# A change to a kernel

A Trainium2 kernel in raw Bass. Each change is traced through the code before it is run; then its result is given, and at the end why.

## The inputs

From the reference program:

~~~python
kernel_name = 'mk_gnn_resnorm_d4_gnn_r32_164f5d'
~~~

The reference program's inputs, by name, type and shape:

~~~text
x: float32 [3125, 256]
src: int32 [53125]
dst: int32 [53125]
edge_attr_4: float32 [53125, 4]
L0_gnn_mlp_w: float32 [5, 512, 256]
L0_gnn_mlp_b: float32 [5, 256]
L0_gnn_ew1: float32 [5, 1, 128]
L0_gnn_ew2: float32 [5, 3, 128]
L0_gnn_bn_g: float32 [5, 256]
L0_gnn_bn_b: float32 [5, 256]
L1_gnn_W: float32 [256, 256]
L1_gnn_b: float32 [256]
L2_gnn_W1: float32 [256, 256]
L2_gnn_b1: float32 [256]
L2_gnn_W2: float32 [256, 256]
L2_gnn_b2: float32 [256]
L3_gnn_W: float32 [256, 256]
L3_gnn_b: float32 [256]
~~~

## The kernel

This version passes the check below. Parts that the changes do not touch are left out, as marked.

~~~python
import concourse.bass as bass
from concourse import mybir
from contextlib import ExitStack
P = 128
N = 3125
F = 256
E = 53125
LAYERS = 5
EPS = 1e-5
NB = -(-N // P)
NR = NB * P
TAIL = N - (NB - 1) * P
CH = 7
CW = 448
NPAD = CH * CW
LASTW = N - (CH - 1) * CW
SUBS = 4
SW = CW // SUBS
GB = 5
NG = NB // GB
GW = GB * P
GSLOT = [1, 1, 1, 0, 1]
CF = NB * CW
EC = -(-E // P)
ELAST = E - (P - 1) * EC
# ... lines 26 to 31 stand in the diff
KW = 3
NK = KW * NW
COPIES = 8
FLD = 5
ROWE = P * FLD
CPR = 1 + EC + 4
GAP = CPR * P - EC * P - WD
# ... lines 39 to 41 left out
CSTEP = CW // (WD * GWIN)
STEPS = CH * CSTEP
HC = NB * WD
START1, START2, START16 = 1, 2, 16
S_BN = 256.0
S_LN = 2048.0
S_TAB = 4096.0
# ... lines 49 to 51 left out
class Steps:
    def __init__(self, eng, sem):
        self.eng, self.sem, self.n = eng, sem, 0
    def __call__(self, ins):
        ins.then_inc(self.sem, 1)
        self.n = self.n + 1
        self.eng.wait_ge(self.sem, self.n)
def build(nc, x, src, dst, attr, mlp_w, mlp_b, ew1, ew2, bn_g, bn_b, w_1, b_1, w_21, b_21, w_22, b_22,
# ... lines 60 to 65 left out
    def flat(ap, offset, dims):
        return bass.AP(ap.tensor, offset, dims)
    ctx = ExitStack()
    with ctx:
        def sb(name, shape, dt):
            return ctx.enter_context(nc.sbuf_tensor(name, shape, dt))
        def sem(name):
            return ctx.enter_context(nc.semaphore(name))
# ... lines 74 to 76 left out
        table = dram("edge_table", (COPIES * CPR, ROWE), f32)
# ... lines 78 to 89 left out
        def cut(base, at, n, dt=f32):
# ... lines 91 to 106 left out
        att = cut(work, 0, 4 * EC).rearrange("p (e k) -> p e k", k=4)
        tab = cut(work, 1664, FLD * EC).rearrange("p (e k) -> p e k", k=FLD)
        sent = cut(work, 3744, GAP * FLD).rearrange("p (e k) -> p e k", k=FLD)
        hring = cut(work, 6864, HB * EB * P // 2, f16).rearrange("p (s c) -> p s c", c=P)
        sel = [cut(work, 7888 + SB * NB * i, SB * NB) for i in range(2)]
        dinvs = cut(work, 8688, EC)
# ... lines 113 to 138 left out
        parts = cut(work, 0, 6400, f16).rearrange("p (t b f) -> p t b f", t=2, f=F)
# ... lines 140 to 146 left out
        xgrp = [cut(work, 8960, GB * F),
# ... lines 148 to 165 left out
        fcol = sb("fcol", [P, 3, LAYERS, 2], f32)
        ewt = sb("ewt", [12, F], f32)
# ... lines 168 to 171 left out
        ln_st = sb("ln_st", [P, GB, 6], f32)
        ln_mv = sb("ln_mv", [P, GB, 2], f32)
        ln_r = sb("ln_r", [P, 2, GB], f32)
# ... lines 175 to 179 left out
        lin_h = [bank(4)[:, 0:CW], bank(5)[:, 0:CW]]
        lin_s = lin.rearrange("p (s f) -> p s f", f=F)
        turn_ps = [bank(6 + t)[0:SW, 0:GW // 2].bitcast(f16) for t in range(2)]
# ... lines 183 to 194 stand in the diff
             "rows_loaded dve_step pool_step es_zeroed vec_step pad_step settled es_free adj_turned adj_turned_out turn_even turn_odd").split()]
        def settle(eng):
            eng.sem_inc(settled, 1)
        class Build:
            def __init__(self, way):
                self.gathered = sem(f"gathered_{way}")
                self.turned = sem(f"turned_{way}")
                self.turned_used = sem(f"turned_used_{way}")
                self.ring_ready = sem(f"ring_ready_{way}")
                self.ring_used = sem(f"ring_used_{way}")
                self.sums_done = sem(f"sums_done_{way}")
                self.win_kept = sem(f"win_kept_{way}")
                self.sums_kept = sem(f"sums_kept_{way}")
                self.es_stored = sem(f"es_stored_{way}")
        fast, slow = Build("fast"), Build("slow")
        (parts_hi, parts_lo, agg_evac, spmm_done, lin_done, lin_evac, hT_even, hT_odd, w_loaded, bc_loaded,
         es_loaded, raw_stored, stats_done, var_ready, std_ready, bn_ready, grp_even, grp_odd, norm_done,
         turned_grp, hT_stored, xT_done, fcol_loaded, x_even, x_odd, op_loaded, eye_added, y_ready, x_stored,
         wt_done, wt_kept, bias_loaded, xr_even, xr_odd, xr2_loaded, ln_var, ln_std, pad_set, ln_rows) = [sem(n) for n in (
             "parts_hi parts_lo agg_evac spmm_done lin_done lin_evac hT_even hT_odd w_loaded bc_loaded "
             "es_loaded raw_stored stats_done var_ready std_ready bn_ready grp_even grp_odd norm_done "
             "turned_grp hT_stored xT_done fcol_loaded x_even x_odd op_loaded eye_added y_ready x_stored "
             "wt_done wt_kept bias_loaded xr_even xr_odd xr2_loaded ln_var ln_std pad_set ln_rows").split()]
        turn_stored, x_loaded = [turn_even, turn_odd], [x_even, x_odd]
# ... lines 219 to 221 left out
        def _(pool):
            nc.gpsimd.iota(iot_i, pattern=[[1, HC]], base=0, channel_multiplier=0).then_inc(consts_i, 1)
            nc.gpsimd.iota(pidx_i[:, :], pattern=[[0, 1]], base=0, channel_multiplier=1).then_inc(consts_i, 1)
            nc.gpsimd.memset(zeros, 0.0).then_inc(zeros_set, 1)
            def gather(b, base):
                for h in range(2):
                    for k in range(KW):
                        nc.gpsimd.indirect_dma_start(
                            win[h][0:NWH[h], k * ROWE:(k + 1) * ROWE], None, table,
# ... lines 231 to 237 stand in the diff
            with pool.If(general):
                pool.wait_ge(es_zeroed, 16 * CH)
                with pool.Fori(0, ROUNDS) as r:
                    pool.wait_ge(idx_ready, r + 2)
                    settle(pool)
                    gather(slow, r)
                    with pool.Fori(0, CH) as c:
                        pool.wait_ge(slow.sums_kept, START1 + (r * CH + c + 1))
                        pool.dma_start(edge_sum[:, ds(c * CW, CW)], es_out[0:12, :],
                                       accum_op=ALU.add).then_inc(slow.es_stored, 16)
                        pool.wait_ge(slow.es_stored, 16 * (r * CH + c + 1))
# ... lines 249 to 254 stand in the diff
            def eyes(c, j, t):
                if t == 0:
                    at = [(0, 0, P), (P, 0, P), (2 * P, 0, P), (3 * P, 0, CW - 3 * P)]
                    bs = [7 * j, 7 * j + 1, 7 * j + 2, 7 * j + 3]
                else:
                    at = [(0, 64, 64), (64, 0, P), (192, 0, P), (320, 0, P)]
                    bs = [7 * j + 3, 7 * j + 4, 7 * j + 5, 7 * j + 6]
                pool.wait_ge(op_loaded, 16 * (CH + c + 1))
                for b, (a, p0, w) in zip(bs, at):
                    last = eye(c, b, a, p0, w)
                last.then_inc(eye_added, 1)
            with pool.Fori(0, CH // 2) as j:
# ... lines 267 to 270 left out
        def _(sp):
            sp.wait_ge(padded, 1)
            full = (P - 1) * EC
            sp.dma_start(src_i[0:P - 1, :], src[0:full].rearrange("(p e) -> p e", e=EC)).then_inc(edges_loaded, 16)
            sp.dma_start(dst_i[0:P - 1, :], dst[0:full].rearrange("(p e) -> p e", e=EC)).then_inc(edges_loaded, 16)
            sp.dma_start(src_i[P - 1:P, 0:ELAST], src[full:E].rearrange("(p e) -> p e", p=1)).then_inc(edges_loaded, 16)
            sp.dma_start(dst_i[P - 1:P, 0:ELAST], dst[full:E].rearrange("(p e) -> p e", p=1)).then_inc(edges_loaded, 16)
            sp.wait_ge(padded, 2)
            sp.dma_start(att[0:P - 1, :, :], attr[0:full, :].rearrange("(p e) k -> p e k", e=EC)).then_inc(attr_loaded, 16)
            sp.dma_start(att[P - 1:P, 0:ELAST, :], attr[full:E, :].rearrange("(p e) k -> p e k", p=1)).then_inc(attr_loaded, 16)
            sp.wait_ge(zeros_set, 1)
            sp.wait_ge(fields_done, 1)
            sp.dma_start(slo_row, slo_h).then_inc(slo_stored, 16)
            sp.wait_ge(slo_stored, 16)
            q = P * EC // 4
            for i in range(4):
                sp.dma_start(slo_bc[:, i * q:(i + 1) * q], flat(slo_row, i * q, [[0, P], [1, q]])).then_inc(slo_loaded, 16)
            zh = zeros.bitcast(f16).rearrange("p (b n) -> p b n", b=NB)
            zf = zeros[:, 0:F]
            sp.dma_start(adj_dram[:, NPAD:NR].rearrange("(b p) n -> p b n", p=P), zh[:, :, 0:NR - NPAD]).then_inc(zero_stored, 16)
            sp.dma_start(rawT[:, :, NPAD:NR].rearrange("h p n -> p h n"),
                         zf[:, 0:128].rearrange("p (h n) -> p h n", h=2)).then_inc(zero_stored, 16)
            sp.dma_start(adjT_dram[NPAD:NR, :].rearrange("r (x c) -> (r x) c", x=2),
                         zeros.bitcast(f16)).then_inc(zero_stored, 16)
            for t in xs[1:]:
                sp.dma_start(t[NPAD:NR, :], zf[0:NR - NPAD, :]).then_inc(zero_stored, 16)
            sp.dma_start(fcol[:, 0, :, :], mlp_b.rearrange("l (h p) -> p (l h)", p=P), allow_slow_non_contiguous=True).then_inc(fcol_loaded, 16)
            sp.dma_start(fcol[:, 1, :, :], bn_g.rearrange("l (h p) -> p (l h)", p=P), allow_slow_non_contiguous=True).then_inc(fcol_loaded, 16)
            sp.dma_start(fcol[:, 2, :, :], bn_b.rearrange("l (h p) -> p (l h)", p=P), allow_slow_non_contiguous=True).then_inc(fcol_loaded, 16)
# ... lines 300 to 313 stand in the diff
            for c in range(CH):
                sp.wait_ge(fast.sums_kept, START1 + c + 1)
                sp.dma_start(edge_sum[:, c * CW:(c + 1) * CW], es_out[0:12, :]).then_inc(fast.es_stored, 16)
# ... lines 317 to 320 left out
            with sp.If(general):
                sp.wait_ge(fast.es_stored, START16 + 16 * CH)
                sp.wait_ge(zeros_set, 2)
                for c in range(CH):
                    sp.dma_start(edge_sum[:, c * CW:(c + 1) * CW], es_out[0:12, :]).then_inc(es_zeroed, 16)
# ... lines 326 to 335 left out
            sp.wait_ge(zero_stored, 16 * 6)
            for g in range(NG):
                if g >= 2:
                    sp.wait_ge(turned_grp, g - 1)
                    sp.wait_ge(parts_hi, g - 1)
                    sp.wait_ge(parts_lo, g - 1)
# ... lines 342 to 344 left out
                else:
                    sp.wait_ge(pad_set, 1)
                    sp.dma_start(v[:, 0:GB - 1, :], x[g * GW:(NB - 1) * P, :].rearrange("(b p) f -> p b f", p=P)).then_inc(grp_loaded[0], 16)
                    sp.dma_start(v[0:TAIL, GB - 1, :], x[(NB - 1) * P:N, :]).then_inc(grp_loaded[0], 16)
                if g >= 1:
                    sp.wait_ge(xT_done, g)
                    sp.dma_start(hT[:, :, (g - 1) * GW:g * GW].rearrange("h p n -> p h n"),
                                 xgrp[0].rearrange("p (h n) -> p h n", h=2)).then_inc(hT_stored, 16)
            sp.wait_ge(xT_done, NG)
            sp.dma_start(hT[:, :, (NG - 1) * GW:NR].rearrange("h p n -> p h n"),
                         xgrp[0].rearrange("p (h n) -> p h n", h=2)).then_inc(hT_stored, 16)
            def load_weights(l):
                sp.wait_ge(lin_done, START1 + CH * l + 1)
                sp.dma_start(wl, mlp_w[ds(l, 1), :, :].rearrange("l (k p) n -> p (l k) n", p=P)).then_inc(w_loaded, 16)
                for i in range(3):
                    sp.dma_start(ewt[4 * i:4 * i + 3, P:F], ew2[ds(l, 1), :, :].rearrange("l k n -> (l k) n")).then_inc(w_loaded, 16)
# ... lines 361 to 370 left out
            def chunk(l, c, t, j, first):
                g = CH * l + c
                sp.wait_ge(agg_evac, START2 + 2 * g + 2)
                sp.dma_start(bc, flat(dinv_row, c * CW, [[0, P], [1, CW]])).then_inc(bc_loaded, 16)
                sp.wait_ge(spmm_done, START2 + 2 * g)
                sp.dma_start(es[0:12, :], edge_sum[:, ds(c * CW, CW)]).then_inc(es_loaded, 16)
                sp.wait_ge(lin_done, START1 + g)
# ... lines 378 to 383 left out
            def products(l):
# ... lines 385 to 387 left out
                sp.wait_ge(parts_lo, NG * (l + 1))
                sp.wait_ge(parts_hi, NG * (l + 1))
# ... lines 390 to 424 left out
            sp.dma_start(nrow[:, 2, :], dout_row[0:NPAD].rearrange("(s p) -> p s", p=SW), allow_slow_non_contiguous=True).then_inc(rows_loaded, 16)
            sp.dma_start(nrow[:, 3, :], dinv2_row[0:NPAD].rearrange("(s p) -> p s", p=SW), allow_slow_non_contiguous=True).then_inc(rows_loaded, 16)
            products(LAST)
            sp.wait_ge(stats_done, START1 + CH * LAYERS)
            def load_x_group(g):
                v = xgrp[g % 2].rearrange("p (b f) -> p b f", f=F)
                if g < NG - 1:
                    sp.dma_start(v, x[g * GW:(g + 1) * GW, :].rearrange("(b p) f -> p b f", p=P)).then_inc(x_loaded[g % 2], 16)
                else:
                    sp.wait_ge(pad_set, 2)
                    sp.dma_start(v[:, 0:GB - 1, :], x[g * GW:(NB - 1) * P, :].rearrange("(b p) f -> p b f", p=P)).then_inc(x_loaded[g % 2], 16)
                    sp.dma_start(v[0:TAIL, GB - 1, :], x[(NB - 1) * P:N, :]).then_inc(x_loaded[g % 2], 16)
            for g in range(2):
                load_raw_group(LAST, g)
                load_x_group(g)
# ... lines 440 to 451 stand in the diff
                             xs[ph][g * GW:(g + 1) * GW, :].rearrange("(b p) f -> p b f", p=P)).then_inc(grp_loaded[GSLOT[g]], 16)
            def rows_cut(ph, g):
                sp.wait_ge(parts_hi, NG * (LAYERS + ph) + g + 1)
                sp.wait_ge(parts_lo, NG * (LAYERS + ph) + g + 1)
            def load_operator(ph, c):
                sp.wait_ge(spmm_done, START2 + 2 * (CH * (LAYERS + ph) + c) + 2)
# ... lines 458 to 460 left out
                settle(sp)
            for ph, (w, b) in enumerate(((w_1, b_1), (w_21, b_21), (w_22, b_22), (w_3, b_3))):
                base = CH * (LAYERS + ph)
                if ph:
                    sp.wait_ge(x_stored, 16 * (NG + CH * ph))
# ... lines 466 to 474 stand in the diff
                def load_x(c, t, ph=ph):
# ... lines 476 to 482 stand in the diff
                    elif isinstance(c, int) and c == CH - 1:
                        at = c * CW + (SUBS - 1) * SW
                        sp.dma_start(out[c * CW:at, :].rearrange("(s p) f -> p s f", p=SW), v[:, 0:SUBS - 1, :]).then_inc(x_stored, 16)
                        sp.dma_start(out[at:N, :], v[0:N - at, SUBS - 1, :]).then_inc(x_stored, 16)
                    else:
# ... lines 488 to 494 stand in the diff
                        sp.wait_ge(x_stored, 16 * (NG + CH * ph) + 16 * c)
                    if not (isinstance(c, int) and c == CH - 1):
# ... lines 497 to 506 left out
                with sp.Fori(0, CH // 2 - 1) as j:
# ... lines 508 to 521 left out
        def _(act):
            act.wait_ge(consts, 1)
            act.wait_ge(slo_loaded, 64)
            q = P * EC // 4
            quarters = [slo_bc[:, i * q:(i + 1) * q] for i in range(2)]
            for v in quarters:
                nc.scalar.activation(v, v, ACT.Abs, bias=pidx_neg[:, 0:1]).then_inc(act_step, 1)
            for i, v in enumerate(quarters):
                act.wait_ge(act_step, i + 1)
# ... lines 531 to 534 left out
            def last_block(w, u):
                nc.scalar.activation(dist[:, u, :], iot[:, 1:P + 1], ACT.Abs,
                                     bias=slom_neg[:, ds(w + (KW - 1) * NW, 1)]).then_inc(dist_ready, 1)
                act.wait_ge(dist_ready, w + 1)
                nc.scalar.activation(ring1[:, KW * u + KW - 1, :], dist[:, u, :], ACT.Relu,
                                     bias=ones_f[:, 0:1], scale=-1.0).then_inc(onehot_act, 1)
            act.wait_ge(keys_ready, 1)
            act.wait_ge(fast.turned, START1 + FLD)
            for u in range(GWIN):
                last_block(u, u)
            with act.Fori(0, CH) as c:
# ... lines 546 to 555 left out
                nc.scalar.activation(es_out[0:12, :], bank(4)[0:12, 0:CW], ACT.Copy).then_inc(fast.sums_kept, 1)
            def high(dst_part, src_rows, scale):
                return nc.scalar.activation(dst_part, src_rows, ACT.Identity, scale=scale)
            for g in range(NG):
# ... lines 560 to 563 left out
                last.then_inc(parts_hi, 1)
                act.wait_ge(turned_grp, g + 1)
                act.wait_ge(hT_stored, 16 * g)
                nc.scalar.activation(xgrp[0], ptr[g % 2], ACT.Copy).then_inc(xT_done, 1)
            def lin_out(l, c):
                g = CH * l + c
                act.wait_ge(lin_done, START1 + g + 2)
                act.wait_ge(raw_stored, START16 + 16 * g)
                act.wait_ge(stats_done, START1 + g)
# ... lines 573 to 576 left out
            def turn_out(l, k):
                for m in range(TURNS):
                    n, slot = (l * (CH - 1) + k) * TURNS + m, m % 2
                    act.wait_ge(adj_turned, n + 1)
                    act.wait_ge(turn_stored[slot], START16 + 16 * ((l * (CH - 1) + k) * (TURNS // 2) + m // 2))
                    nc.scalar.activation(turn[slot][0:SW, :], turn_ps[slot], ACT.Copy).then_inc(adj_turned_out, 1)
                    act.wait_ge(adj_turned_out, 2 + n + 1)
# ... lines 584 to 588 left out
            def chunks_out(l, turning):
                if turning:
                    act.wait_ge(parts_hi, NG * (l + 1))
                    act.wait_ge(parts_lo, NG * (l + 1))
# ... lines 593 to 607 left out
            def turned_high(l, g):
# ... lines 609 to 612 left out
                last.then_inc(parts_hi, 1)
# ... lines 614 to 628 left out
            act.wait_ge(var_ready, LAYERS)
            nc.scalar.activation(bnsc[:, 1, :], bnsc[:, 0, :], ACT.Sqrt).then_inc(std_ready, 1)
            act.wait_ge(bn_ready, LAYERS)
# ... lines 632 to 635 left out
            for g in range(NG):
# ... lines 637 to 639 left out
                act.wait_ge(ln_rows, g + 1)
                for b in range(GB):
                    last = high(parts[:, 0, g * GB + b, :], xgrp[g % 2][:, b * F:(b + 1) * F], S_LN)
                last.then_inc(parts_hi, 1)
            def rows_high(ph, g):
# ... lines 645 to 651 left out
                last.then_inc(parts_hi, 1)
            ln_n = NG
            for ph in range(4):
# ... lines 655 to 658 left out
                def agg_out(c, ph=ph, scale=scale):
                    g = CH * (LAYERS + ph) + c
                    act.wait_ge(lin_done, START1 + g + 1)
# ... lines 662 to 682 left out
        def _(dve):
            V = nc.vector
            link = Steps(dve, dve_step)
            for b in (fast, slow):
                dve.sem_inc(b.ring_used, GWIN)
                dve.sem_inc(b.win_kept, GWIN)
                dve.sem_inc(b.sums_kept, START1)
                dve.sem_inc(b.sums_done, CSTEP)
                dve.sem_inc(b.turned, START1)
            dve.sem_inc(fast.es_stored, START16)
            dve.sem_inc(es_free, START1)
            dve.sem_inc(hist_used, HB)
            dve.sem_inc(adj_turned_out, 2)
            dve.sem_inc(turn_even, START16)
            dve.sem_inc(turn_odd, START16)
            dve.sem_inc(sel_used, 2)
            dve.sem_inc(agg_evac, START2 + 2)
            dve.sem_inc(lin_done, START1 + 1)
            dve.sem_inc(spmm_done, START2)
            dve.sem_inc(lin_evac, START2)
            dve.sem_inc(raw_stored, START16)
            dve.sem_inc(stats_done, START1)
            V.memset(src_i, 0)
            V.memset(dst_i, 4095).then_inc(padded, 1)
            V.memset(att.rearrange("p e k -> p (e k)"), 0.0).then_inc(padded, 1)
# ... lines 708 to 713 left out
            dve.wait_ge(consts_i, 2)
# ... lines 715 to 718 left out
            V.tensor_scalar(ident_h[:, :], iot[:, 0:P], pidx[:, 0:1], None, ALU.is_equal).then_inc(consts, 1)
            dve.wait_ge(edges_loaded, 16 * 4)
# ... lines 721 to 724 left out
            V.tensor_copy(slo_h, slo_i).then_inc(fields_done, 1)
# ... lines 726 to 739 left out
            dve.wait_ge(hist_used, HB + EC // EB + 1)
# ... lines 741 to 746 left out
            V.scalar_tensor_tensor(tab[:, :, 0], src_i, 4096.0, dst_i, ALU.mult, ALU.add)
            dve.wait_ge(slo_loaded, 64)
            q = P * EC // 4
# ... lines 750 to 754 left out
            link(V.tensor_tensor(degs[:, 3, :, :], degs[:, 2, :, :], degs[:, 2, :, :], ALU.mult))
            link(V.tensor_tensor(degs[:, 3, :, :], degs[:, 3, :, :], degs[:, 0, :, :], ALU.mult))
            link(V.tensor_scalar(degs[:, 3, :, :], degs[:, 3, :, :], -0.5, 1.5, ALU.mult, ALU.add))
            link(V.tensor_tensor(degs[:, 3, :, :], degs[:, 3, :, :], degs[:, 2, :, :], ALU.mult))
            link(V.tensor_tensor(degs[:, 1, :, :], degs[:, 3, :, :], degs[:, 4, :, :], ALU.mult))
            V.tensor_scalar(degs[:, 5, :, :], degs[:, 1, :, :], 1.0 / S_BN, None, ALU.mult).then_inc(deg_done, 1)
            V.tensor_scalar(scl[:, :, :], degs[:, 1, :, :], S_BN, None, ALU.mult)
            link(V.tensor_scalar(degs[:, 2, 0, :], degs[:, 1, 0, :], S_TAB, None, ALU.mult))
            link(V.tensor_copy(dtab[:, 0, :], degs[:, 2, 0, :]))
# ... lines 764 to 770 stand in the diff
                    v = sel[t].rearrange("p (e b) -> p e b", b=NB)
                    dve.wait_ge(sel_ready, 2 * i + t + 1)
                    link(V.tensor_tensor(v, bank(6 + t)[:, 0:SB * NB].rearrange("p (e b) -> p e b", b=NB),
# ... lines 774 to 783 stand in the diff
            link(V.tensor_tensor(cmp_h, iot[:, 0:NW].unsqueeze(2).broadcast_to((P, NW, 26)),
                                 dwl_h.unsqueeze(1).broadcast_to((P, NW, 26)), ALU.is_gt))
            V.tensor_reduce(part, cmp_h, AX.X, ALU.add).then_inc(part_ready, 1)
# ... lines 787 to 790 left out
            V.tensor_scalar(starts[:, :, 1], starts[:, :, 0], COPIES - 1, None, ALU.bitwise_and)
            link(V.tensor_scalar(starts[:, :, 2], starts[:, :, 0], 3, None, ALU.logical_shift_right))
            link(V.scalar_tensor_tensor(starts[:, :, 3], starts[:, :, 1], float(CPR), starts[:, :, 2], ALU.mult, ALU.add))
# ... lines 794 to 797 left out
            def split(b, r, f):
                val = bank(2 * (f % 2), 2).rearrange("p (k w) -> p k w", w=2 * P)[:, 0:KW, 0:NW]
                v = [v3[:, :, 4 * a + f - 1].rearrange("p (k w) -> p k w", w=NW) for a in range(3)]
                q1, q2 = (x.rearrange("p (k w) -> p k w", w=NW) for x in (rest1, rest2))
                dve.wait_ge(b.turned, START1 + FLD * r + f + 1)
                link(V.tensor_copy(v[0], val))
                link(V.tensor_tensor(q1, val, v[0], ALU.subtract))
                dve.sem_inc(b.turned_used, 1)
                link(V.tensor_copy(v[1], q1))
                link(V.tensor_tensor(q2, q1, v[1], ALU.subtract))
                link(V.tensor_copy(v[2], q2))
            def fields(b, r):
                dve.wait_ge(b.turned, START1 + FLD * r + 1)
                k3 = [x.rearrange("p (k w) -> p k w", w=NW) for x in (key_i, fa_i, mask)]
                link(V.tensor_copy(k3[0], bank(0, 2).rearrange("p (k w) -> p k w", w=2 * P)[:, 0:KW, 0:NW]))
                dve.sem_inc(b.turned_used, 1)
# ... lines 814 to 816 left out
                link(V.tensor_scalar(fa_i, key_i, WD - 1, None, ALU.bitwise_and))
                V.scalar_tensor_tensor(key2, fb_i, float(WD), fa_i, ALU.mult, ALU.add)
                link(V.scalar_tensor_tensor(dlom, fa_i, 1.0, mask, ALU.add, ALU.mult))
                link(V.tensor_scalar(fb_i, key_i, 12, P - 1, ALU.logical_shift_right, ALU.bitwise_and))
                link(V.scalar_tensor_tensor(slom, fb_i, 1.0, mask, ALU.add, ALU.mult))
            def one_hots(b, r, w0, step, s):
                dve.wait_ge(b.sums_done, r * STEPS + step + 1)
                d4 = dlom.rearrange("p (k w) -> p k w", w=NW)[:, :, ds(w0, GWIN)]
                V.tensor_tensor(ringd[:, ds(s, 1), :, :, :].rearrange("p s k w c -> p (s k) w c"), d4.unsqueeze(3).broadcast_to((P, KW, GWIN, WD)),
                                iot[:, 1:WD + 1].unsqueeze(1).unsqueeze(1).broadcast_to((P, KW, GWIN, WD)), ALU.is_equal)
                for u in range(GWIN):
                    dve.wait_ge(b.ring_used, r * NW + w0 + u + 1)
                    for k in range(KW):
                        at = ds(w0 + (k * NW + u), 1)
                        if b is slow or k < KW - 1:
                            V.tensor_scalar(ring1[:, KW * u + k, :], iot[:, 1:P + 1], slom[:, at], None, ALU.is_equal)
# ... lines 833 to 839 stand in the diff
            dve.wait_ge(captured, 1)
            V.memset(slom_neg[:, NK:NK + GWIN], 0.0)
            link(V.tensor_scalar(slom_neg[:, 0:NK], slom, -1.0, None, ALU.mult))
            dve.sem_inc(keys_ready, 1)
            for f in range(1, FLD):
                split(fast, 0, f)
            round_steps = link.n - n0 - 1
            with dve.Fori(0, CH) as c:
                with dve.Fori(0, CSTEP) as s:
# ... lines 849 to 851 left out
            link(V.tensor_scalar(flag[:, :], flag_f[:, 1:2], -1.0, 1.0, ALU.mult, ALU.add))
            dve.sem_inc(flag_ready, 1)
            dve.wait_ge(fast.win_kept, GWIN + NW)
            general = dve.value_load(flag[0:1, 0:1], min_val=0, max_val=1)
            n0 = link.n
            with dve.If(general):
# ... lines 858 to 860 left out
                dve.sem_inc(zeros_set, 1)
# ... lines 862 to 868 left out
                with dve.Fori(0, ROUNDS) as r:
                    link.n = n1 + r * (round_steps + 1)
                    dve.wait_ge(slow.turned, START1 + FLD * r)
                    link(V.tensor_scalar(idx[:, :], idx[:, :], float(KW), None, ALU.add))
                    dve.sem_inc(idx_ready, 1)
# ... lines 874 to 877 left out
                    with dve.Fori(0, CH) as c:
# ... lines 879 to 887 left out
                        dve.wait_ge(es_free, START1 + r * CH + c)
                        V.tensor_copy(es_out[0:12, :], bank(4)[0:12, 0:CW]).then_inc(slow.sums_kept, 1)
# ... lines 890 to 893 left out
            dve.sem_inc(built, 1)
            pad_link = Steps(dve, pad_step)
            def low(part_lo, rows, scale, part_hi):
                return V.scalar_tensor_tensor(part_lo, rows, scale, part_hi, ALU.mult, ALU.subtract)
            for g in range(NG):
                if g == NG - 1:
                    dve.wait_ge(turned_grp, g - 1)
                    dve.wait_ge(parts_hi, g - 1)
                    dve.wait_ge(parts_lo, g - 1)
                    pad_link(V.memset(rbuf[0][:, (GB - 1) * F:GB * F], 0.0))
                    dve.sem_inc(pad_set, 1)
                dve.wait_ge(parts_hi, g + 1)
# ... lines 906 to 908 left out
                last.then_inc(parts_lo, 1)
            def agg_out(l, c, t):
                g = CH * l + c
                dve.wait_ge(bc_loaded, 16 * (g + 1))
                dve.wait_ge(lin_done, START1 + g + 1)
                for h in range(2):
                    dve.wait_ge(spmm_done, START2 + 2 * g + h + 1)
                    V.tensor_tensor(agg[:, h, :], acc[t][h], bc, ALU.mult).then_inc(agg_evac, 1)
# ... lines 917 to 921 left out
            def norm_factors(l, steps):
# ... lines 923 to 927 left out
                dve.sem_inc(var_ready, 1)
# ... lines 929 to 933 left out
                dve.sem_inc(bn_ready, 1)
            def row_sums(c):
                V.tensor_reduce(dop[:, ds(c, 1), :].rearrange("p c b -> p (c b)"), adj_chunk(c), AX.X, ALU.add).then_inc(dout_part, 1)
            def layer(l, degrees=False):
# ... lines 938 to 947 left out
                dve.wait_ge(stats_done, START1 + CH * l + CH)
# ... lines 949 to 952 left out
            def groups_low(l):
                for g in range(NG):
                    dve.wait_ge(parts_hi, NG * (l + 1) + g + 1)
# ... lines 956 to 958 left out
                    last.then_inc(parts_lo, 1)
# ... lines 960 to 970 left out
            def layer_norm(v, rows, nb, n):
# ... lines 972 to 974 left out
                settle(dve)
# ... lines 976 to 980 left out
                dve.sem_inc(ln_var, 1)
                dve.wait_ge(ln_std, n)
                for b in range(nb):
                    last = V.tensor_scalar(v[:, b, :], v[:, b, :], ln_mv[0:rows, b, 0:1], ln_r[0:rows, 1, b:b + 1],
                                           ALU.subtract, ALU.mult)
                link(last)
            for g in range(NG):
# ... lines 988 to 993 stand in the diff
                dve.wait_ge(x_loaded[g % 2], 16 * (g // 2 + 1) + 16 * (g == NG - 1))
# ... lines 995 to 1007 stand in the diff
            link(V.reciprocal(nrow[:, 0, :], nrow[:, 0, :]))
            link(V.tensor_tensor(nrow[:, 0, :], nrow[:, 0, :], nrow[:, 1, :], ALU.mult))
            def rows_low(ph, g):
                dve.wait_ge(parts_hi, NG * (LAYERS + ph) + g + 1)
                for b in range(GB):
                    n = g * GB + b
                    last = low(parts[:, 1, n, :], rbuf[GSLOT[g]][:, b * F:(b + 1) * F],
                               scl[:, 1, n:n + 1] if ph < 3 else S_LN, parts[:, 0, n, :])
                last.then_inc(parts_lo, 1)
            ln_n = NG
            for ph in range(4):
# ... lines 1019 to 1022 left out
                if ph == 3:
                    dve.wait_ge(wt_done, 1)
                    link(V.tensor_copy(wd.rearrange("p h n -> p (h n)"), bank(6)))
                    dve.sem_inc(wt_kept, 1)
                row_bias = bias[0:SW, :]
                def rows_out(c, t, j, ph=ph):
# ... lines 1029 to 1037 left out
                    dve.wait_ge(lin_done, START1 + g + 2)
# ... lines 1039 to 1046 left out
                    dve.sem_inc(lin_evac, 2)
# ... lines 1048 to 1054 left out
                    dve.sem_inc(y_ready, 1)
                per = [2 + 5, 2, 3 + 5, 2 + 5][ph]
                n0 = link.n
# ... lines 1058 to 1069 left out
        def _(pe):
            T = nc.tensor
            pe.wait_ge(consts, 1)
# ... lines 1073 to 1086 left out
            with pe.Fori(0, EC // (2 * SB)) as i:
                for t in range(2):
                    pe.wait_ge(sel_used, 2 * i + t + 1)
                    for k in range(SB):
                        for a in range(2):
                            last = T.matmul(bank(6 + t)[:, NB * k:NB * (k + 1)],
                                            cols[:, :, ds(i * (2 * SB) + t * SB + k, 1)].rearrange("q p e -> q (p e)"),
# ... lines 1094 to 1098 left out
            def turn_fields(b, r):
                pe.wait_ge(b.gathered, 16 * 2 * KW * (r + 1))
                pe.wait_ge(b.win_kept, GWIN + NW * r)
                for f in range(FLD):
                    if f >= 2:
                        pe.wait_ge(b.turned_used, FLD * r + f - 1)
                    to = bank(2 * (f % 2), 2).rearrange("p (k w) -> p k w", w=2 * P)
                    for k in range(KW):
                        for h in range(2):
                            rows = win[h][0:NWH[h], k * ROWE:(k + 1) * ROWE].rearrange("w (e f) -> w e f", f=FLD)[:, :, f]
                            last = T.transpose(to[:, k, h * P:h * P + NWH[h]], rows, ident[0:NWH[h], 0:NWH[h]])
# ... lines 1110 to 1117 stand in the diff
                            pe.wait_ge(b.ring_ready, r * NW + w0 + u + 1)
                            if b is fast:
                                pe.wait_ge(onehot_act, w0 + u + 1)
                            pe.wait_ge(b.win_kept, r * NW + w0 + u + 1)
                            for k in range(KW):
# ... lines 1123 to 1128 stand in the diff
                                                v3[:, ds(w0 + (k * NW + u), 1), :].rearrange("p e c -> p (e c)"),
                                                ringd[:, s, k, u, :],
                                                start=(k == 0), stop=(k == KW - 1))
# ... lines 1132 to 1138 left out
            with pe.If(general):
                with pe.Fori(0, ROUNDS) as r:
# ... lines 1141 to 1161 left out
            def turn_batch(l, k, m):
                pe.wait_ge(adj_turned_out, (l * (CH - 1) + k) * TURNS + m + 1)
# ... lines 1164 to 1169 left out
                last.then_inc(adj_turned, 1)
# ... lines 1171 to 1194 left out
            def first_product(g, k0, layer=None, turn_group=None):
# ... lines 1196 to 1200 left out
                for k in range(NG):
                    pe.wait_ge(parts_hi, k0 + k + 1)
                    pe.wait_ge(parts_lo, k0 + k + 1)
# ... lines 1204 to 1288 left out
~~~

## The check

Each version is built for the chip and then run in the instruction-level simulator with its race detector on. The run must end, and the outputs must be finite and agree with the reference within bounds. A version can fail by a data race, a semaphore race, a deadlock, NaN or inf, wrong values, a read of memory that it has not written, or a refusal by the build. The simulator fills memory that was never written with NaN and refuses most reads of bytes that still belong to an earlier tile.

## Change 1, to the kernel above

~~~diff
--- before.py
+++ after.py
@@ -26,6 +26,8 @@
 EB = 8
 HB = 4
 SB = 16
+HALF1 = 7
+EH = 2 * SB * HALF1
 WD = 16
 NW = NPAD // WD
 NWH = [P, NW - P]
@@ -183,12 +185,12 @@
         ptr = [bank(2 + 3 * t, 3)[:, 0:GB * F] for t in range(2)]
         def adj_chunk(c):
             return adj[:, ds(c * CF, CF)].rearrange("p (b n) -> p b n", n=CW)
-        (consts_i, consts, zeros_set, padded, attr_loaded, act_step, dist_ready, onehot_act, keys_ready, zero_stored, edges_loaded, fields_done, slo_stored, slo_loaded,
+        (consts_i, consts, zeros_set, padded, attr_loaded, act_step, dist_ready, onehot_act, keys_ready, table_step, zero_stored, edges_loaded, fields_done, slo_stored, slo_loaded,
          hist_ready, hist_used, deg_done, root_in, root_out, onehot_t, tab_ready, sel_ready, sel_used,
          table_done, table_stored, part_ready, starts_ready, idx_ready, rows_stored,
          built, flag_ready, captured, cap_summed, adj_stored, adj_restored, dout_part, dout_ready, dout_stored,
          rows_loaded, dve_step, pool_step, es_zeroed, vec_step, pad_step, settled, es_free, adj_turned, adj_turned_out, turn_even, turn_odd) = [sem(n) for n in (
-             "consts_i consts zeros_set padded attr_loaded act_step dist_ready onehot_act keys_ready zero_stored edges_loaded fields_done slo_stored slo_loaded "
+             "consts_i consts zeros_set padded attr_loaded act_step dist_ready onehot_act keys_ready table_step zero_stored edges_loaded fields_done slo_stored slo_loaded "
              "hist_ready hist_used deg_done root_in root_out onehot_t tab_ready sel_ready sel_used "
              "table_done table_stored part_ready starts_ready idx_ready rows_stored "
              "built flag_ready captured cap_summed adj_stored adj_restored dout_part dout_ready dout_stored "
@@ -231,7 +233,7 @@
                             bass.IndirectOffsetOnAxis(ap=idx[0:NWH[h], h * KW + k:h * KW + k + 1], axis=0),
                         ).then_inc(b.gathered, 16)
             pool.wait_ge(idx_ready, 1)
-            pool.wait_ge(table_stored, 16 * (2 * COPIES + 1))
+            pool.wait_ge(table_stored, 16 * (3 * COPIES + 1))
             gather(fast, 0)
             pool.wait_ge(flag_ready, 1)
             general = pool.value_load(flag[0:1, 0:1], min_val=0, max_val=1)
@@ -249,6 +251,14 @@
                         pool.sem_inc(es_free, 1)
             with pool.Else():
                 pool.nop()
+            for g in range(NG):
+                pool.wait_ge(parts_hi, NG * LAYERS + g + 1)
+                pool.wait_ge(ln_rows, g + 1)
+                for b in range(GB):
+                    n = g * GB + b
+                    last = nc.gpsimd.scalar_tensor_tensor(parts[:, 1, n, :], xgrp[g % 2][:, b * F:(b + 1) * F], S_LN,
+                                                          parts[:, 0, n, :], ALU.mult, ALU.subtract)
+                last.then_inc(parts_lo, 1)
             def eye(c, b, at, p0, w):
                 v = adj_chunk(c)[:, ds(b, 1), at:at + w].rearrange("p b n -> p (b n)")
                 return nc.gpsimd.tensor_tensor(v, v, ident_h[:, p0:p0 + w], ALU.add)
@@ -300,14 +310,17 @@
             sp.wait_ge(deg_done, 1)
             for t, row in enumerate((dinv_row, dinv2_row)):
                 sp.dma_start(row.rearrange("(b p) -> p b", p=P), degs[:, 5, t, :], allow_slow_non_contiguous=True).then_inc(rows_stored, 16)
-            sp.wait_ge(table_done, 1)
+            sp.dma_start(table[0:1, :], sent[0:1, 0:P, :].rearrange("p e k -> p (e k)")).then_inc(table_stored, 16)
             for j in range(COPIES):
-                at = (j * CPR * P + P - WD * j) * FLD
-                sp.dma_start(flat(table, at, [[EC * FLD, P], [1, EC * FLD]]),
-                             tab.rearrange("p e k -> p (e k)")).then_inc(table_stored, 16)
-                sp.dma_start(flat(table, at + P * EC * FLD, [[GAP * FLD, 1], [1, GAP * FLD]]),
+                at = (j * CPR * P + P - WD * j + P * EC) * FLD
+                sp.dma_start(flat(table, at, [[GAP * FLD, 1], [1, GAP * FLD]]),
                              sent[0:1, :, :].rearrange("p e k -> p (e k)")).then_inc(table_stored, 16)
-            sp.dma_start(table[0:1, :], sent[0:1, 0:P, :].rearrange("p e k -> p (e k)")).then_inc(table_stored, 16)
+            for half, (lo, hi) in enumerate(((0, EH), (EH, EC))):
+                sp.wait_ge(table_done, half + 1)
+                for j in range(COPIES):
+                    at = (j * CPR * P + P - WD * j + lo) * FLD
+                    sp.dma_start(flat(table, at, [[EC * FLD, P], [1, (hi - lo) * FLD]]),
+                                 tab[:, lo:hi, :].rearrange("p e k -> p (e k)")).then_inc(table_stored, 16)
             def store_adj(c, done):
                 sp.dma_start(adj_dram[:, c * CW:(c + 1) * CW].rearrange("(b p) n -> p b n", p=P),
                              adj_chunk(c)).then_inc(done, 16)
@@ -440,12 +453,13 @@
             for g in range(NG):
                 if g + 2 < NG:
                     load_raw_group(LAST, g + 2)
-                sp.wait_ge(y_ready, g + 1)
-                sp.wait_ge(parts_hi, NG * LAYERS + g + 1)
+                sp.wait_ge(ln_rows, g + 1)
                 sp.dma_start(xs[0][g * GW:(g + 1) * GW, :].rearrange("(b p) f -> p b f", p=P),
                              xgrp[g % 2].rearrange("p (b f) -> p b f", f=F)).then_inc(x_stored, 16)
                 sp.wait_ge(x_stored, 16 * (g + 1))
                 if g + 2 < NG:
+                    sp.wait_ge(parts_hi, NG * LAYERS + g + 1)
+                    sp.wait_ge(parts_lo, NG * LAYERS + g + 1)
                     load_x_group(g + 2)
             def load_rows(ph, g):
                 sp.dma_start(rbuf[GSLOT[g]].rearrange("p (b f) -> p b f", f=F),
@@ -466,9 +480,11 @@
                     load_rows(ph, 3)
                     rows_cut(ph, 2)
                     load_rows(ph, 4)
+                else:
+                    rows_cut(ph, NG - 1)
                 sp.wait_ge(lin_done, START1 + base + 1)
                 if ph:
-                    sp.wait_ge(y_ready, NG + CH * ph)
+                    sp.wait_ge(y_ready, CH * ph)
                 sp.dma_start(wt if ph == 3 else wd, w.rearrange("(h p) n -> p h n", p=P)).then_inc(bias_loaded, 16)
                 sp.dma_start(bias[0:SW, :], flat(b, 0, [[0, SW], [1, F]])).then_inc(bias_loaded, 16)
                 rows_cut(ph, NG - 1)
@@ -476,7 +492,7 @@
                     sp.dma_start(rbuf[t][0:SW, 0:SUBS * F].rearrange("p (s f) -> p s f", f=F),
                                  xs[ph][ds(c * CW, CW), :].rearrange("(s p) f -> p s f", p=SW)).then_inc(xr_loaded[t], 16)
                 def store_y(c, t, ph=ph, base=base):
-                    sp.wait_ge(y_ready, NG + CH * ph + c + 1)
+                    sp.wait_ge(y_ready, CH * ph + c + 1)
                     v = rbuf[t][0:SW, 0:SUBS * F].rearrange("p (s f) -> p s f", f=F)
                     if ph < 3:
                         sp.dma_start(xs[ph + 1][ds(c * CW, CW), :].rearrange("(s p) f -> p s f", p=SW), v).then_inc(x_stored, 16)
@@ -488,7 +504,7 @@
                         sp.dma_start(out[ds(c * CW, CW), :].rearrange("(s p) f -> p s f", p=SW), v).then_inc(x_stored, 16)
                 def dense(c, t, first, ph=ph, base=base):
                     if ph == 2:
-                        sp.wait_ge(y_ready, NG + CH * ph + c)
+                        sp.wait_ge(y_ready, CH * ph + c)
                         sp.dma_start(xr2[0:SW, :, :], xs[1][ds(c * CW, CW), :].rearrange("(s p) f -> p s f", p=SW)).then_inc(xr2_loaded, 16)
                     if not first:
                         store_y(c - 1, 1 - t)
@@ -764,7 +780,7 @@
             V.tensor_tensor(dtab[:, 1, :], degs[:, 2, 0, :], dtab[:, 0, :], ALU.subtract).then_inc(tab_ready, 1)
             link(hi_onehot(shi_h))
             n0 = link.n
-            with dve.Fori(0, EC // (2 * SB)) as i:
+            def lookup(i):
                 link.n = n0 + 4 * i
                 for t in range(2):
                     e0 = i * (2 * SB) + t * SB
@@ -774,10 +790,21 @@
                                          oh_hi[:, ds(e0, SB), :], ALU.mult))
                     dve.sem_inc(sel_used, 1)
                     link(V.tensor_reduce(dinvs[:, ds(e0, SB)], v, AX.X, ALU.add))
+            def values(lo, hi):
+                d = dinvs[:, lo:hi]
+                steps(V.tensor_scalar(d, d, S_BN / S_TAB, None, ALU.mult))
+                V.tensor_tensor(tab[:, lo:hi, 1:FLD], att[:, lo:hi, :], d.unsqueeze(2).broadcast_to((P, hi - lo, 4)),
+                                ALU.mult).then_inc(table_done, 1)
+            dve.wait_ge(attr_loaded, 32)
+            steps = Steps(dve, table_step)
+            with dve.Fori(0, HALF1) as i:
+                lookup(i)
+            link.n = n0 + 4 * HALF1
+            values(0, EH)
+            with dve.Fori(HALF1, EC // (2 * SB)) as i:
+                lookup(i)
             link.n = n0 + 4 * (EC // (2 * SB))
-            link(V.tensor_scalar(dinvs, dinvs, S_BN / S_TAB, None, ALU.mult))
-            dve.wait_ge(attr_loaded, 32)
-            V.tensor_tensor(tab[:, :, 1:FLD], att, dinvs.unsqueeze(2).broadcast_to((P, EC, 4)), ALU.mult).then_inc(table_done, 1)
+            values(EH, EC)
             link(V.tensor_scalar(dwl_i, dst_i.rearrange("p (g x) -> p g x", x=WD)[:, :, WD - 1], 4, None,
                                  ALU.logical_shift_right))
             link(V.tensor_copy(dwl_h, dwl_i))
@@ -833,7 +860,7 @@
                         last = V.tensor_scalar(ring2[:, KW * u + k, :], iot[:, 0:HC], key2[:, at], None, ALU.is_equal)
                     last.then_inc(b.ring_ready, 1)
             dve.wait_ge(zero_stored, 16 * 6)
-            dve.wait_ge(table_stored, 16 * (2 * COPIES + 1))
+            dve.wait_ge(table_stored, 16 * (3 * COPIES + 1))
             n0 = link.n
             fields(fast, 0)
             V.tensor_reduce(flag_f[:, 0:1], mask, AX.X, ALU.add).then_inc(captured, 1)
@@ -988,6 +1015,8 @@
                 xg = xgrp[g % 2].rearrange("p (b f) -> p b f", f=F)
                 if g == NG - 1:
                     dve.wait_ge(x_stored, 16 * (g - 1))
+                    dve.wait_ge(parts_hi, NG * LAYERS + g - 1)
+                    dve.wait_ge(parts_lo, NG * LAYERS + g - 1)
                     link(V.memset(xg[:, GB - 1, :], 0.0))
                     dve.sem_inc(pad_set, 1)
                 dve.wait_ge(turned_grp, NG * LAYERS + g + 1)
@@ -995,13 +1024,6 @@
                 link(V.tensor_tensor(xgrp[g % 2], ptr[g % 2], xgrp[g % 2], ALU.add))
                 layer_norm(xg, P, GB, g + 1)
                 dve.sem_inc(ln_rows, 1)
-                dve.wait_ge(parts_hi, NG * LAYERS + g + 1)
-                for b in range(GB):
-                    n = g * GB + b
-                    last = low(parts[:, 1, n, :], xg[:, b, :], S_LN, parts[:, 0, n, :])
-                link(last)
-                dve.sem_inc(parts_lo, 1)
-                dve.sem_inc(y_ready, 1)
             dve.wait_ge(rows_loaded, 32)
             link(V.tensor_scalar(nrow[:, 1, :], nrow[:, 2, :], 1.0, None, ALU.min))
             link(V.tensor_scalar(nrow[:, 0, :], nrow[:, 2, :], 1.0, None, ALU.max))
@@ -1110,8 +1132,6 @@
                     last.then_inc(b.turned, 1)
             def windows(b, r):
                 with pe.Fori(0, CH) as c:
-                    pe.wait_ge(b.sums_kept, START1 + r * CH + c)
-                    settle(pe)
                     for s in range(CSTEP):
                         w0 = c * (CSTEP * GWIN) + s * GWIN
                         for u in range(GWIN):
@@ -1123,6 +1143,8 @@
                                 last = T.matmul(bank(u)[:, 0:HC], ring1[:, KW * u + k, :], ring2[:, KW * u + k, :],
                                                 start=(k == 0), stop=(k == KW - 1))
                             last.then_inc(b.ring_used, 1)
+                        if s == 0:
+                            pe.wait_ge(b.sums_kept, START1 + r * CH + c)
                         for u in range(GWIN):
                             for k in range(KW):
                                 last = T.matmul(bank(4)[0:12, (s * GWIN + u) * WD:(s * GWIN + u + 1) * WD],
~~~

### Trace

1. Hunks in order.
 - Constants HALF1 = 7 and EH = 224.
 - New semaphore `table_step`.
 - Pool waits for 3*COPIES+1 = 25 table stores, not 17.
 - Pool takes over the `low` cut of the five LayerNorm groups (xgrp, parts[:, 1], parts_lo).
 - SP stores the sentinels before `table_done`, then the table in two halves.
 - SP stores xs[0] after `ln_rows`, and reloads xgrp only after hi and lo are cut.
 - SP gets `else: rows_cut(ph, NG - 1)`.
 - The y_ready targets lose NG, in four places.
 - DVE splits the lookup loop 0..7 and 7..13, with `values` per half.
 - DVE waits for 25 table stores.
 - DVE waits on parts_hi and parts_lo before the last memset.
 - DVE drops its cut and its y_ready increment.
 - PE moves the sums_kept wait after the step 0 window matmuls, and `settle(pe)` goes.

2. Table counts. EC = ceil(53125/128) = 416, and EC // 32 = 13. SP issues 1 row 0 store, 8 sentinel stores and 2*8 half stores, 25 in all. Both waiters ask for 16*25 = 400, so only the full total passes.

3. Addresses. Half 0 copies 224*5 = 1120 words per partition at row pitch 2080. Half 1 starts lo*5 = 1120 later and copies 192*5 = 960, so 1120+960 = 2080 with no hole or overlap. Sentinel j sits at the old `at + P*EC*FLD`. GAP = 5*128-16 = 624 rows, so copy j ends at (j+1)*CPR*P + P - 16(j+1), which is the start of copy j+1. The destinations are disjoint.

4. Is `sent` written before its earlier store? SP has now waited on `deg_done`, no longer on `table_done`. Its fill is not printed. The old order held by `table_done`, a DVE increment, and the DVE text from the `deg_done` instruction to the old `table_done` is printed whole, with no write of `sent`. A DVE fill therefore precedes `deg_done` in the DVE's strict FIFO, with many linked steps between. A fill on another engine that DVE had waited for before `deg_done` reaches SP through `deg_done` too; the left-out lines decide the rest. `sent` occupies words 3744 to 6864; hring starts at 6864, so the lookup scratch does not touch it.

5. Link counting on DVE. Each `lookup` makes two links per t, four per trip. Trip 0 starts at n0, trip 6 at n0+24. After it link.n = n0+28, and trip 7 sets n0+4*7 = n0+28, the same number. Trip 12 ends at n0+52, which the final line sets. `values` uses its own counter, table_step 1 then 2, so dve_step is undisturbed. The later `n0 = link.n` rebinding comes after all calls of `lookup`.

6. Data for the halves. `values(0, EH)` reads dinvs 0:224, written by trips 0..6 (7*32 = 224), the last closed by `link(V.tensor_reduce(...))`. The multiply waits on `steps`. att is covered by `dve.wait_ge(attr_loaded, 32)`, and SP issued those loads before waiting for deg_done, so there is no cycle. Field 0 was written earlier on DVE. While SP reads tab[:, 0:224], DVE later writes only tab[:, 224:416]. The half stores wait for table_done 1 and 2 respectively.

7. Pool cut, operands. in0 is xgrp fp32 in SBUF, scalar S_LN is an immediate, in1 and out are fp16 parts in SBUF. No PSUM is touched, so the GpSimd prohibition does not apply. The Trainium skill does not say whether scalar_tensor_tensor is offered on GpSimd; this stays the build risk. Each core works on its own partitions and no instruction reads another core's output. Each core reaches the fifth instruction after its first four, and `last.then_inc` fires when all eight cores are done.

8. Pool cut, ordering. parts_hi >= 25+g+1 covers the ACT writes of parts[:, 0], ln_rows >= g+1 covers the DVE writes of xgrp. PE reads of the old parts[:, 1]: DVE waited for spmm_done in `agg_out` and for stats_done of the last layer before these groups, so ln_rows carries that to Pool. Later writers of parts need phase 0 products, which wait on parts_lo per group.

9. xgrp reuse. Group 2 goes into slot 0: SP at g = 0 waits x_stored 16, parts_hi 26, parts_lo 26, so store, ACT read and Pool read of group 0 are over. Group 3 follows likewise with 27. For group 4 the DVE memset waits x_stored 48 (groups 0, 1, 2), parts_hi 28 and parts_lo 28, which is group 2, the last holder of slot 0. SP then loads after pad_set 2. DVE's add waits x_loaded[0] >= 16*3+16 = 64, all four loads of that slot. The removed DVE parts_hi wait is thus replaced on every path to an overwrite.

10. Does parts_lo race with two incrementers? DVE brings it to 25 before its ln_rows increments; Pool brings it to 30; DVE's rows_low for phase 1 needs rows loaded from phase 0 outputs, hence PE's waits on parts_lo 26..30. The increments never overlap.

11. Can these waits form a cycle? Pool's block stands after the general branch, and DVE finishes that branch before `built`. Pool's eyes come after op_loaded beyond the first CH loads, in a later phase that already needs the cut. At g = 4 DVE waits for Pool group 2, which needs ACT group 2 and ln_rows 3, both reachable. SP at g = 2 does wait for pad_set 2, and DVE's memset needs the x_stored 48, parts_hi 28 and parts_lo 28 that SP waited for just before. No cycle.

12. y_ready. The five LayerNorm increments are gone; the phase ones are one per chunk. Phase 1 start waits 7, store of chunk c waits 7*ph+c+1: first 1, middle (ph 1, c 3) 11, last 28. x_stored still counts NG stores. Phase 0 used to learn through y_ready that the cut was over; `rows_cut(0, 4)` now waits 30 on both semaphores before the weights are loaded. No y_ready wait with NG stays in print.

13. PE windows. GWIN = 4 from the sum step's bank numbering (banks 0..3; CSTEP = 448/(16*4) = 7). At c = 1, s = 0 PE writes banks 0..3 under ring_ready and win_kept while ACT may still copy bank 4. Different banks do not collide. The bank 4 matmuls come after sums_kept >= START1+1, the same target as before. At c = 6 it is START1+6, and at the next round START1+7.

14. Did the old early wait protect anything else? Banks 0..3 hold turned fields at round start; ring_ready comes from `one_hots`, after linked `split` reads on DVE. ring1 and ring2 reuse goes by ring_used. ringd reuse goes by sums_done, still seven ahead. For a deadlock the copy of chunk 0 would have to need window matmuls of chunk 1; it needs only chunk 0's sums, already issued. `settle(pe)` only increments `settled`, and no printed line waits on that; lines left out cannot be ruled on.

15. Weighing. No printed line leaves an access unordered or a count off. The riskiest new access is Pool's read of xgrp against the reload, closed by `sp.wait_ge(parts_lo, NG * LAYERS + g + 1)` and, for the pad, by DVE's parts_lo wait. What remains is Pool operand legality and the unseen lines. The forecast is a pass.

Verdict before the run: it passes the check (chance of passing: 80 in 100).

### Result

The version was refused by the build.

~~~text
ValueError: I-147: Engine Pool is invalid for TensorScalarPtr instruction. Must be DVE. A scalar_tensor_tensor runs only on the Vector engine (DVE), and the compiler refuses the program. Use nc.vector.scalar_tensor_tensor
  line 1308, in kernel: build(nc, *args)
  line 223, in build: @block.gpsimd
  line 259, in _: last = nc.gpsimd.scalar_tensor_tensor(parts[:, 1, n, :], xgrp[g % 2][:, b * F:(b + 1) * F], S_LN,
~~~

## Trying a fix

Step 7 left this open as the build risk: line 259, `last = nc.gpsimd.scalar_tensor_tensor(...)`, is refused with I-147 because that instruction must be on DVE. Pool needs separate scale and subtract; scaling `xgrp` in place must await SP's `x_stored`, and the subtract must await the scale.

~~~diff
--- before.py
+++ after.py
@@ -219,4 +219,5 @@
              "wt_done wt_kept bias_loaded xr_even xr_odd xr2_loaded ln_var ln_std pad_set ln_rows").split()]
         turn_stored, x_loaded = [turn_even, turn_odd], [x_even, x_odd]
+        ln_scaled = sem("ln_scaled")
         hT_loaded, grp_loaded, xr_loaded = [hT_even, hT_odd], [grp_even, grp_odd], [xr_even, xr_odd]
         block = ctx.enter_context(nc.Block())
@@ -255,8 +256,11 @@
                 pool.wait_ge(parts_hi, NG * LAYERS + g + 1)
                 pool.wait_ge(ln_rows, g + 1)
+                pool.wait_ge(x_stored, 16 * (g + 1))
+                nc.gpsimd.tensor_scalar(xgrp[g % 2], xgrp[g % 2], S_LN, None, ALU.mult).then_inc(ln_scaled, 1)
+                pool.wait_ge(ln_scaled, g + 1)
                 for b in range(GB):
                     n = g * GB + b
-                    last = nc.gpsimd.scalar_tensor_tensor(parts[:, 1, n, :], xgrp[g % 2][:, b * F:(b + 1) * F], S_LN,
-                                                          parts[:, 0, n, :], ALU.mult, ALU.subtract)
+                    last = nc.gpsimd.tensor_tensor(parts[:, 1, n, :], xgrp[g % 2][:, b * F:(b + 1) * F],
+                                                   parts[:, 0, n, :], ALU.subtract)
                 last.then_inc(parts_lo, 1)
             def eye(c, b, at, p0, w):
~~~

The refused instruction is gone. `parts_hi` and `x_stored` put the in-place write after ACT's and SP's reads; `parts_lo` still holds back every reload. SP stores without waiting for Pool's cut of that group, so no cycle arises. Multiplying by 2048 is exact in fp32. The risks are whether Pool accepts `tensor_scalar`, its mixed fp32 and fp16 subtract, and faults the refusal hid in left-out lines. A pass is more likely than not. Chance of passing: 70 in 100.

The patched version passed the check.

The run confirms that Pool accepts `tensor_scalar` with an immediate and the mixed fp32 and fp16 `tensor_tensor`; it was not run on a chip. The patch cures the fault for the check and keeps the cut on Pool. It gives up the overlap of Pool's cut with SP's store of the same group; a separate buffer for the product would spare the `x_stored` wait. The `ln_scaled` wait was not tested alone.

## Why change 1 failed

An instruction must exist on the engine that issues it, whatever memories its operands lie in. The message is the source of this rule for `scalar_tensor_tensor`. Before the change the same arithmetic went through `low`, which returns `V.scalar_tensor_tensor(...)` with `V = nc.vector`, so the rule was kept. Buffers, immediates and semaphore counts play no part in the refusal.

On a chip. The build refuses this version, so no program exists and nothing reaches a chip.

The trace in hindsight. Step 7 found no PSUM operand and left the legality of the instruction itself open as the build risk. Step 15 then let that open question weigh less than the ordering argument, and the forecast was a pass.

The printed code gave a warning: every other `scalar_tensor_tensor` in it is issued through `V`, while the elementwise call in `eye` is `nc.gpsimd.tensor_tensor`. That is no proof, but the added call had no precedent on its engine, and the refusal is certain for whoever knows the engine rule.

The ordering of steps 8 and 9 was not tried by the refused build. The patched version passed with those waits, but it also waits for `x_stored` before Pool writes `xgrp`.

Step 13 speaks of "the sum step's bank numbering" for GWIN = 4, a value not printed; banks 0 to 3 are an inference. Step 1 miscounted: it says the y_ready targets lose NG in four places, and the diff shows three. Step 4 calls the DVE text from `deg_done` to the old `table_done` printed whole, but the body of `hi_onehot`, which that text calls, is not printed, so its argument about the fill of `sent` rests in part on a left-out line.

To carry over. When a change moves an instruction to another engine, check first that this instruction exists on the new engine, separately from its operands' memories and its waits: here `scalar_tensor_tensor` is refused on Pool, though Pool's `tensor_scalar` and `tensor_tensor` are accepted.
